# A change to a kernel

A Trainium2 kernel in raw Bass. Each change is traced through the code before it is run; then its result is given, and at the end why.

## The inputs

From the reference program:

~~~python
kernel_name = 'mk_hybrid_d1_jaxref_r4_8a3b77'
~~~

The reference program's inputs, by name, type and shape:

~~~text
L0_attn_a_x: float32 [8, 1024, 256]
L0_attn_a_Wq: float32 [256, 256]
L0_attn_a_Wk: float32 [256, 256]
L0_attn_a_Wv: float32 [256, 256]
L0_attn_a_Wo: float32 [256, 256]
L0_attn_b_maa_x: float32 [256]
L0_attn_b_maa_w: float32 [256]
L0_attn_b_maa_k: float32 [256]
L0_attn_b_maa_v: float32 [256]
L0_attn_b_maa_r: float32 [256]
L0_attn_b_maa_g: float32 [256]
L0_attn_b_maa_w1: float32 [256, 160]
L0_attn_b_maa_w2: float32 [5, 32, 256]
L0_attn_b_Wr: float32 [256, 256]
L0_attn_b_Wk: float32 [256, 256]
L0_attn_b_Wv: float32 [256, 256]
L0_attn_b_Wo: float32 [256, 256]
L0_attn_b_gate_w1: float32 [256, 64]
L0_attn_b_gate_w2: float32 [64, 256]
L0_attn_b_time_decay: float32 [256]
L0_attn_b_decay_w1: float32 [256, 64]
L0_attn_b_decay_w2: float32 [64, 256]
L0_attn_b_u: float32 [4, 64]
L0_attn_b_ln_g: float32 [256]
L0_attn_b_ln_b: float32 [256]
L0_ffn_w_gate: int32 [768, 256]
L0_ffn_w_up: int32 [768, 256]
L0_ffn_w_down: int32 [256, 768]
~~~

## The kernel

This version passes the check below. Parts that the changes do not touch are left out, as marked.

~~~python
import concourse.bass as bass
from concourse import mybir
from contextlib import ExitStack
NB, T, D = 8, 1024, 256
NT = T // 128
HALF = 512
NC = D // 128
NH, DH = 16, 16
HG = 4
NG = NH // HG
HID = 768
NM = HID // 128
DMIX, NMIX = 32, 5
DLOW = 64
WH = 64
# ... lines 16 to 20 left out
LEVELS = 7
# ... lines 22 to 45 left out
def psum_plan():
    p = []
    def add(kind, n, who):
# ... lines 49 to 100 left out
PLAN = psum_plan()
NTH = {(kind, i): n for n, (kind, i, _) in enumerate(PLAN)}
_seen = {"act": 0, "dve": 0}
RANK = []
# ... lines 105 to 107 left out
def build(nc, x_in, w_at, cs, b_vec, b_mat, ffn_w, consts, out, stop_after=None):
# ... lines 109 to 112 left out
    with ctx:
# ... lines 114 to 116 left out
        def sem(name):
            s = ctx.enter_context(nc.semaphore(name))
            sems.append(s)
            return s
# ... lines 121 to 123 left out
        xn = attn[:, :, :, :].rearrange("p i g t -> p i (g t)")[:, :, 0:D]
# ... lines 125 to 137 left out
        lng = sb("lng", [128, 2, D])
# ... lines 139 to 155 left out
        gmv = sb("gmv", [128, 2, 8, 2])
        grs = sb("grs", [128, 2, 8])
# ... lines 158 to 160 left out
        at = [0]
        def take(n, dt=f32, first=None):
            if first is not None:
                at[0] = first
            a = arena[:, at[0]:at[0] + n]
            at[0] += n
            assert at[0] <= ARENA, at[0]
            return a if dt == f32 else a.bitcast(dt)
# ... lines 169 to 183 left out
        at[0] = 0
# ... lines 185 to 189 left out
        wlow = part("wlow", [128, 1, 2 * NC * HID + NM * D])
        wgul = wlow[:, 0, 0:2 * NC * HID].rearrange("p (c n) -> p c n", c=NC)
        wdl = wlow[:, 0, 2 * NC * HID:].rearrange("p (m n) -> p m n", m=NM)
        tb = take(1024).rearrange("p (f t) -> p f t", f=2)
        ub = take(1024).rearrange("p (f t) -> p f t", f=2)
        hb = take(1024).rearrange("p (f t) -> p f t", f=2)
        def ct(a):
            return a.rearrange("p (c t) -> p c t", c=NC)
        xx_f = take(2048, f32, 0)
        xx, zT = ct(xx_f), ct(xx_f)
        xxx_f = take(2048)
        xxx, kn = ct(xxx_f), xxx_f.rearrange("p (c n i) -> p c n i", c=NC, n=NT)
        lora_f = take(2048)
        lora, S = ct(lora_f), lora_f[:, 0:1024].rearrange("p (c n j) -> p c n j", c=NC, n=NT)
        xf_f = take(4096)
        xf = xf_f.rearrange("p (b c t) -> p b c t", b=2, c=NC)
        A = xf_f.rearrange("p (c n h t) -> p c n h t", c=NC, n=NT, h=2)
        th = take(1024)
        wdec = ct(take(2048))
        kk = ct(take(2048))
        ku = ct(take(2048))
# ... lines 211 to 217 stand in the diff
        s_w = sem("weights_loaded")
        s_cast = sem("weights_cast")
        s_zero = sem("consts_zeroed")
        s_split = sem("weights_split")
        s_low = sem("weights_low_stored")
        s_flag = sem("flag_moved")
        filled = sem("psum_filled")
        act_emptied = sem("act_emptied")
        dve_emptied = sem("dve_emptied")
        x_loaded = [sem(f"x_loaded{i}") for i in (0, 1)]
        arena_set = sem("arena_set")
# ... lines 229 to 252 left out
        x_high = [sem("x_high1"), sem("x_high3")]
        h_high = [sem("h_high1"), sem("h_high3")]
        h_low = [sem("h_low1"), sem("h_low3")]
        wlow_loaded = [sem("wlow_loaded1"), sem("wlow_loaded3")]
        xx_done = sem("xx_done")
# ... lines 258 to 264 stand in the diff
        q_updated = sem("q_updated")
        k_updated = sem("k_updated")
        s_zeroed = sem("s_zeroed")
        s_chain = sem("s_chain")
        gn_stat = sem("gn_stat")
        gn_aggr = sem("gn_aggr")
        gn_eps = sem("gn_eps")
        gn_rstd = sem("gn_rstd")
        gn_lng = sem("gn_lng")
# ... lines 274 to 279 stand in the diff
            eng.wait_ge(filled, NTH[kind, i] + 1)
        def wait_emptied(eng, kind, i):
            n = NTH[kind, i]
            eng.wait_ge(emptied[PLAN[n][2]], RANK[n])
        def wait_bank(eng, kind, i):
            n = NTH[kind, i] - RING
            if n >= 0:
                eng.wait_ge(emptied[PLAN[n][2]], RANK[n])
        NW = 2 * NC * HID + NM * D
        WF_AT = 22 * 1024
        with nc.Block() as block:
            @block.sync
            def _(sp):
                def load(dst, src):
                    sp.dma_start(dst, src).then_inc(s_w, 16)
                for k, w in enumerate(w_at[0:3]):
                    load(wqkv[:, :, D * k:D * k + D], w.rearrange("(c p) n -> p c n", p=128))
# ... lines 297 to 301 left out
                for k in range(4):
                    load(bm[:, :, D * k:D * k + D], b_mat[k].rearrange("(c p) n -> p c n", p=128))
# ... lines 304 to 312 left out
                for k in range(2):
                    load(lng[:, k, :], b_vec[1 + k].partition_broadcast(128))
# ... lines 315 to 338 left out
            def _(dve):
# ... lines 340 to 342 left out
                gate, up = (wf[:, NC * HID * r:NC * HID * (r + 1)].rearrange("p (c n) -> p c n", c=NC) for r in (0, 1))
# ... lines 344 to 350 left out
                dve.tensor_tensor(wgul[:, :, 0:HID], gate, wgu[:, :, 0:HID].bitcast(f32), ALU.subtract).then_inc(s_split, 1)
# ... lines 352 to 364 left out
        with nc.Fori(0, NB) as b:
            with nc.Block() as block:
                @block.sync
                def _(sp):
# ... lines 369 to 372 left out
                    for m in (0, 1):
                        heads = slice(8 * m, 8 * m + 8)
# ... lines 375 to 406 left out
                def _(pool):
# ... lines 408 to 411 left out
                    def ln_scale(k, f):
                        pool.wait_ge(ln_aggr[k], 4 * f + 4)
                        v = mv[:, 4 * f:4 * f + 4, 1:2].rearrange("p i a -> p (i a)")
                        pool.tensor_scalar(v, v, 1e-5, 1.0, ALU.add, ALU.mult).then_inc(ln_eps[k], 1)
# ... lines 416 to 440 left out
                    def ffn(s):
                        for e in range(2 * NM):
                            f, m = e // NM, e % NM
                            cols = slice(HALF * f, HALF * f + HALF)
# ... lines 445 to 447 left out
                    def over_sums(g):
                        for f in (0, 1):
# ... lines 450 to 452 left out
                            pool.tensor_tensor(a, a, sumT[:, f, :].rearrange("p (i t) -> p i t", i=4),
                                               ALU.mult).then_inc(attn_normed, 1)
# ... lines 455 to 460 left out
                        if g and u == NORM_AT:
                            over_sums(g - 1)
                    over_sums(NG - 1)
                    ln_scale(1, 0)
                    ln_scale(1, 1)
# ... lines 466 to 475 stand in the diff
                        a = xf[:, n // 4 % 2, c, HALF * f:HALF * f + HALF]
                        pool.tensor_tensor(a, a, xT[:, c, 1 + HALF * f:1 + HALF * f + HALF], ALU.add).then_inc(mix_added, 1)
                    wait_emptied(pool, "w", 3)
                    src, at_, n = wdec, 0, 512
                    for l in range(LEVELS):
# ... lines 481 to 484 left out
                        pool.tensor_tensor(dst, s2[:, :, :, 0], s2[:, :, :, 1], ALU.mult).then_inc(tot_done, 1)
                        src, at_, n = dst, at_ + n, n // 2
                    wait_filled(pool, "vb", 3)
                    pool.memset(A, 0.0).then_inc(a_zeroed, 1)
                    pool.memset(S[:, :, 0, :], 0.0).then_inc(s_zeroed, 1)
                    for l in range(LEVELS):
                        m = 1 << l
                        tm = wdec if l == 0 else tot[:, :, 1024 - 1024 // (m // 2) // 1:1024 - 1024 // m // 1 + 0]
                        for c in range(NC):
                            wait_filled(pool, "level", 4 * l + 2 * c + 1)
                            kv = kk[:, c, :].rearrange("p (n a m) -> p n a m", a=2, m=m)[:, :, 0, :]
                            w = tm[:, c, :].rearrange("p (n a) -> p n a", a=2)[:, :, 1:2].broadcast_to([128, 512 // m, m])
                            if l:
                                pool.wait_ge(k_updated, 2 * (l - 1) + c + 1)
                            pool.tensor_tensor(kv, kv, w, ALU.mult).then_inc(k_updated, 1)
                    for n in range(4):
                        pool.wait_ge(gn_aggr, 8 * n + 8)
                        v = gmv[:, n % 2, :, 1:2].rearrange("p i a -> p (i a)")
                        pool.tensor_scalar(v, v, 0.00064, 1.0, ALU.add, ALU.mult).then_inc(gn_eps, 1)
                        pool.wait_ge(gn_eps, n + 1)
# ... lines 505 to 518 stand in the diff
                @block.scalar
                def _(act):
                    def copy_xT(k, ns=range(4)):
                        for n in ns:
                            f, c = n // 2, n % 2
                            wait_filled(act, f"ln{k}", n)
                            act.activation(xT[:, c, 1 + HALF * f:1 + HALF * f + HALF], bank(f"ln{k}", n)[:, :],
                                           ACT.Copy).then_inc(act_emptied, 1)
                    copy_xT(0)
                    def mid(e):
                        act.wait_ge(rem_done, e + 1)
                        m, f, q = e // 4, e // 2 % 2, e % 2
                        act.activation(spl[:, m, q, 1, HALF * f:HALF * f + HALF].rearrange("p (a n) -> p a n", a=2),
                                       ta[e % 4], ACT.Copy).then_inc(mid_done, 1)
                    def high(e):
                        m, f, q = e // 4, e // 2 % 2, e % 2
                        act.wait_ge(roped, e + 1)
                        act.activation(spl[:, m, q, 0, HALF * f:HALF * f + HALF].rearrange("p (a n) -> p a n", a=2),
                                       ta[e % 4], ACT.Copy).then_inc(hi_done, 1)
                        if e % 4:
                            mid(e - 1)
                    def v_out(n):
                        wait_filled(act, "v", n)
                        act.activation(vp[:, 2 * n:2 * n + 2, :, 0:DH],
                                       bank("v", n)[:, :].rearrange("p (i h d) -> p i h d", i=2, h=NH),
                                       ACT.Copy).then_inc(act_emptied, 1)
# ... lines 545 to 553 left out
                    def pv_out(g):
                        act.wait_ge(pv_units, (g + 1) * len(UNITS))
                        for f in (0, 1):
                            act.activation(attn[:, 4 * f:4 * f + 4, g, :],
                                           PB[6 + f][:, :].rearrange("p (i t) -> p i t", i=4),
                                           ACT.Copy).then_inc(pv_copied, 1)
# ... lines 560 to 574 left out
                    def ffn(k, s):
                        def x_parts(ns):
                            for n in ns:
                                f, c = n // 2, n % 2
                                wait_filled(act, f"ln{k}", n)
                                act.activation(xh[:, c, HALF * f:HALF * f + HALF], bank(f"ln{k}", n)[:, :],
                                               ACT.Copy).then_inc(x_high[s], 1)
                        def h_part(e):
                            f, m = e // NM, e % NM
                            wait_emptied(act, f"gu{k}", 2 * e + 1)
                            act.activation(hh[:, m, HALF * f:HALF * f + HALF], hb[:, e % 2, :],
                                           ACT.Copy).then_inc(h_high[s], 1)
# ... lines 587 to 610 left out
                                           ACT.Tanh).then_inc(act_emptied, 1)
                    for n in range(4):
                        c, f = n % 2, n // 2
                        w = wdec[:, c, HALF * f:HALF * f + HALF]
                        wait_filled(act, "w", n)
# ... lines 616 to 627 stand in the diff
                        act.activation(gt[:, 2 * n:2 * n + 2, :], bank("g", n)[:, :].rearrange("p (i n) -> p i n", i=2),
                                       ACT.Copy).then_inc(act_emptied, 1)
                    for n in range(4):
                        c, f = n % 2, n // 2
                        wait_filled(act, "k", n)
                        act.activation(kk[:, c, HALF * f:HALF * f + HALF], bank("k", n)[:, :],
                                       ACT.Copy).then_inc(act_emptied, 1)
                    for n in range(4):
                        wait_filled(act, "vb", n)
                        act.activation(vt[:, 2 * n:2 * n + 2, :], bank("vb", n)[:, :].rearrange("p (i n) -> p i n", i=2),
                                       ACT.Copy).then_inc(act_emptied, 1)
                    for n in range(4):
                        wait_filled(act, "kt", n)
                        act.activation(kn[:, n // 2, 4 * (n % 2):4 * (n % 2) + 4, :],
                                       bank("kt", n)[:, :].rearrange("p (n i) -> p n i", n=4),
                                       ACT.Copy).then_inc(act_emptied, 1)
                    for n in range(4):
                        f, c = n // 2, n % 2
                        wait_filled(act, "zt", n)
                        act.activation(zT[:, c, HALF * f:HALF * f + HALF], bank("zt", n)[:, :],
                                       ACT.Copy).then_inc(act_emptied, 1)
                    ffn(3, 1)
                @block.vector
                def _(dve):
                    def ln_tile(k, i):
                        dve.bn_stats(stats[:, i, :], xres[:, i, :]).then_inc(ln_stat[k], 1)
                    def ln_half(k, f):
# ... lines 655 to 659 left out
                        for i in range(4 * f, 4 * f + 4):
                            dve.tensor_scalar(xn[:, i, :], xres[:, i, :], mv[:, i, 0:1], rstd[:, i:i + 1],
                                              ALU.subtract, ALU.mult).then_inc(ln_out[k], 1)
                    def residual(kind, n, s, scale=None):
                        wait_filled(dve, kind, n)
                        a = xres[:, 2 * n:2 * n + 2, :].rearrange("p i c -> p (i c)")
                        if scale is None:
                            dve.tensor_tensor(a, bank(kind, n)[:, :], a, ALU.add).then_inc(dve_emptied, 1)
                        else:
                            dve.scalar_tensor_tensor(out=a, in0=bank(kind, n)[:, :], scalar=scale, in1=a,
                                                     op0=ALU.mult, op1=ALU.add).then_inc(dve_emptied, 1)
                        dve.wait_ge(dve_emptied, RANK[NTH[kind, n]])
# ... lines 672 to 682 left out
                    def rotary(e):
# ... lines 684 to 693 left out
                        dve.tensor_tensor(main, ps, cos, ALU.mult).then_inc(dve_emptied, 1)
                        dve.wait_ge(rot_chain, 2 * e + 1)
                        dve.tensor_tensor(turned, turned, sin, ALU.mult).then_inc(rot_chain, 1)
                        wait_emptied(dve, "qk", e)
                        dve.wait_ge(rot_chain, 2 * e + 2)
                        dve.tensor_tensor(main, main, turned, ALU.add).then_inc(roped, 1)
                    for e in range(8):
                        rotary(e)
                    def max_piece(g, k):
                        h, (i, s0, n, col) = max_item_of(k)
                        wait_filled(dve, "max", g * NPC + k)
                        dve.reduce_max(mxp[:, g % 2, h, col:col + 1], bank("max", g * NPC + k)[:, 0:n],
                                       axis=AX.X).then_inc(dve_emptied, 1)
# ... lines 707 to 726 left out
                    def aug_out(g):
# ... lines 728 to 730 left out
                        dve.tensor_copy(augT[:, g % 2, :], bank("aug", g)[0:96, 0:64].bitcast(bf16)).then_inc(dve_emptied, 1)
                    for g in range(NG):
# ... lines 733 to 738 left out
                        dve.wait_ge(dve_emptied, RANK[NTH["max", g * NPC + NPC - 1]])
# ... lines 740 to 742 left out
                        dve.tensor_scalar(aug[:, 0, :, :], mg[:, :, 0:8], -1.0, None, ALU.mult).then_inc(aug_chain, 1)
                        dve.wait_ge(aug_chain, 6 * g + 2)
                        dve.scalar_tensor_tensor(out=af, in0=mg[:, :, 0:8], scalar=-1.0, in1=aug[:, 0, :, :],
                                                 op0=ALU.mult, op1=ALU.subtract).then_inc(aug_chain, 1)
# ... lines 747 to 756 left out
                    def x_low(k, s, ns):
                        for n in ns:
# ... lines 759 to 761 left out
                            dve.tensor_tensor(xl[:, c, cols], bank(f"ln{k}", n)[:, :], xh[:, c, cols].bitcast(f32),
                                              ALU.subtract).then_inc(dve_emptied, 1)
# ... lines 764 to 767 left out
                    def ffn(k, s):
                        def down(n):
                            residual(f"dn{k}", n, k, 0.5 * S8 * S8 * S8)
                        for e in range(2 * NM):
# ... lines 772 to 775 left out
                            dve.scalar_tensor_tensor(out=u, in0=tb[:, e % 2, :], scalar=1.0,
                                                     in1=bank(f"gu{k}", 2 * e)[:, :], op0=ALU.add,
                                                     op1=ALU.mult).then_inc(dve_emptied, 1)
                            wait_filled(dve, f"gu{k}", 2 * e + 1)
                            dve.wait_ge(dve_emptied, RANK[NTH[f"gu{k}", 2 * e]])
                            if e >= 2:
                                dve.wait_ge(h_low[s], e - 1)
                            dve.tensor_tensor(hb[:, e % 2, :], bank(f"gu{k}", 2 * e + 1)[:, :], u,
                                              ALU.mult).then_inc(dve_emptied, 1)
                            dve.wait_ge(dve_emptied, RANK[NTH[f"gu{k}", 2 * e + 1]])
# ... lines 786 to 791 left out
                    def differences(n):
                        f, c = n // 2, n % 2
                        cols = slice(HALF * f, HALF * f + HALF)
# ... lines 795 to 798 left out
                        dve.scalar_tensor_tensor(out=xxx[:, c, cols], in0=xx[:, c, cols], scalar=vec[:, 0, c:c + 1],
                                                 in1=now, op0=ALU.mult, op1=ALU.add).then_inc(xxx_done, 1)
                    def mixed(n):
                        mi, f, c = n // 4, n // 2 % 2, n % 2
                        cols = slice(HALF * f, HALF * f + HALF)
# ... lines 804 to 811 left out
                        dve.scalar_tensor_tensor(out=xf[:, mi % 2, c, cols], in0=bank("mix", n)[:, :],
                                                 scalar=vec[:, 1 + fi, c:c + 1], in1=xx[:, c, cols],
                                                 op0=ALU.add, op1=ALU.mult).then_inc(dve_emptied, 1)
# ... lines 815 to 820 left out
                    mixed(1)
                    for n in range(2, 4 * NMIX):
                        mixed(n)
                    for c in range(NC):
                        wait_emptied(dve, "k", 2 + c)
# ... lines 826 to 834 stand in the diff
                    for l in range(LEVELS):
# ... lines 836 to 856 stand in the diff
                            n = 2 * c + ch // 4
                            wait_filled(dve, "kv", n)
                            if ch:
                                dve.wait_ge(s_chain, 2 * (ch - 1) + c + 1)
                            kv = bank("kv", n)[:, WH * (ch % 4):WH * (ch % 4) + WH]
                            dve.scalar_tensor_tensor(out=S[:, c, ch + 1, :], in0=S[:, c, ch, :],
                                                     scalar=tot[:, c, 1008 + ch:1009 + ch], in1=kv,
                                                     op0=ALU.mult, op1=ALU.add).then_inc(s_chain, 1)
                            if ch in (3, NT - 2):
                                dve.wait_ge(s_chain, 2 * ch + c + 1)
                                dve.engine_nop().then_inc(dve_emptied, 1)
                    for n in range(4):
                        wait_filled(dve, "y", n)
                        if n >= 2:
                            dve.wait_ge(gn_chain, 3 * (n - 2) + 1)
                        ps = bank("y", n)[:, :].rearrange("p (a j) -> p a j", j=WH)
                        for a in range(8):
                            dve.bn_stats(gst[:, a, :], ps[:, a, :]).then_inc(gn_stat, 1)
                        dve.wait_ge(gn_stat, 8 * n + 8)
# ... lines 876 to 888 stand in the diff
                        residual("ob", n, 2)
                    ffn(3, 1)
                @block.tensor
                def _(pe):
                    mm = pe.matmul
                    def transpose_x(k, ns=range(4)):
                        for n in ns:
                            f, c = n // 2, n % 2
                            wait_bank(pe, f"ln{k}", n)
                            for j in range(4):
                                i = 4 * f + j
                                pe.wait_ge(ln_out[k], i + 1)
                                last = pe.transpose(bank(f"ln{k}", n)[:, 128 * j:128 * j + 128],
                                                    xn[:, i, 128 * c:128 * c + 128], ident[:, :])
                            last.then_inc(filled, 1)
# ... lines 904 to 907 left out
                    def qk_item(e):
# ... lines 909 to 911 left out
                        w0 = D * q + 128 * m
                        for c in range(NC):
                            last = mm(bank("qk", e)[:, :], wqkv[:, c, w0:w0 + 128], xcols(c, f),
                                      start=(c == 0), stop=(c == NC - 1))
                        last.then_inc(filled, 1)
                    def v_item(n):
                        wait_bank(pe, "v", n)
                        for a in (0, 1):
                            for c in range(NC):
                                last = mm(bank("v", n)[:, D * a:D * a + D], xtile(c, 2 * n + a), wqkv[:, c, 2 * D:3 * D],
                                          start=(c == 0), stop=(c == NC - 1))
                        last.then_inc(filled, 1)
                    def max_item(g, k):
# ... lines 925 to 928 left out
                        diag = s0 + n == 128 * (i + 1)
# ... lines 930 to 933 left out
                        last.then_inc(filled, 1)
                    def score_item(g, k):
# ... lines 936 to 941 left out
                        mm(ps[:, 0:n], kst[0:AUG + 3, h, 128 * j:128 * j + 128], qst[0:AUG + 3, h, t0:t0 + n],
                           start=True, stop=True).then_inc(filled, 1)
# ... lines 944 to 965 left out
                    for t in range(NSC + DELAY):
# ... lines 967 to 970 left out
                        if NPC <= t < NSC + NPC and t % NPC == AUG_AT:
# ... lines 972 to 974 left out
                            pe.transpose(bank("aug", g)[0:96, 0:64].bitcast(bf16),
                                         aug[:, :, :, :].rearrange("p r h i -> p (r h i)"), identb[:, :]).then_inc(filled, 1)
# ... lines 977 to 996 left out
                    for n in range(4):
                        pe.wait_ge(attn_normed, 2 * NG - 1 + n // 2)
                        out_proj(n, 0, (NG - 1,))
                        out_proj(n, 1, range(NG)).then_inc(filled, 1)
                        if n == 2:
                            transpose_x(1, (0, 1))
                    def ffn(k, s, general):
# ... lines 1004 to 1007 left out
                        def down(n):
# ... lines 1009 to 1015 left out
                            last.then_inc(filled, 1)
                        if general:
                            pe.wait_ge(wlow_loaded[s], 16)
                        for f in (0, 1):
                            cols = slice(HALF * f, HALF * f + HALF)
                            wait_emptied(pe, f"ln{k}", 2 * f + 1)
                            for e in range(2 * NM):
# ... lines 1023 to 1027 left out
                                products(bank(f"gu{k}", 2 * NM * f + e)[:, :],
                                         [(w[:, c, rows], x[:, c, cols]) for c in range(NC)
                                          for w in ((wgu, wgul) if general else (wgu,)) for x in (xh, xl)]
                                         ).then_inc(filled, 1)
# ... lines 1032 to 1044 left out
                    def mix_item(mi, q):
# ... lines 1046 to 1049 left out
                        mm(bank("mix", n)[:, :], mw2[:, fi, 128 * co:128 * co + 128],
                           lora[:, fi // 4, HALF * f:HALF * f + HALF], start=True, stop=True).then_inc(filled, 1)
                    for n in range(4):
# ... lines 1053 to 1062 left out
                        last.then_inc(filled, 1)
                    def hidden(kind, r, w0, slot, n0):
                        for f in (0, 1):
# ... lines 1066 to 1070 left out
                            last.then_inc(filled, 1)
                    def channel_major(kind, w0, slot, n0):
                        for n in range(4):
# ... lines 1074 to 1076 left out
                            for c in range(NC):
                                last = mm(bank(kind, n)[:, :], bm[:, c, w0 + 128 * co:w0 + 128 * co + 128],
                                          xf[:, slot, c, HALF * f:HALF * f + HALF], start=(c == 0), stop=(c == NC - 1))
                            last.then_inc(filled, 1)
                    for mi in range(NMIX):
# ... lines 1082 to 1087 left out
                        if mi == 3:
                            for n in range(4):
# ... lines 1090 to 1092 left out
                                mm(bank("w", n)[:, :], low2[:, 1, 128 * co:128 * co + 128],
                                   th[:, HALF * f:HALF * f + HALF], start=True, stop=True).then_inc(filled, 1)
                            channel_major("r", 0, 0, 2)
                        if mi == 4:
                            for n in range(4):
                                wait_bank(pe, "g", n)
                                for a in (0, 1):
                                    last = mm(bank("g", n)[:, D * a:D * a + D], th[:, 128 * (2 * n + a):128 * (2 * n + a) + 128],
                                              low2[:, 0, :], start=True, stop=True)
                                last.then_inc(filled, 1)
                            channel_major("k", D, 1, 3)
                            for n in range(4):
                                pe.wait_ge(mix_added, 16 + 2 * (n // 2) + 2)
                                wait_bank(pe, "vb", n)
                                for a in (0, 1):
                                    i = 2 * n + a
                                    for c in range(NC):
                                        last = mm(bank("vb", n)[:, D * a:D * a + D], xf[:, 0, c, 128 * i:128 * i + 128],
# ... lines 1111 to 1141 stand in the diff
                        wait_bank(pe, "kt", n)
                        for a in range(4):
                            ch = 4 * (n % 2) + a
                            last = pe.transpose(bank("kt", n)[:, 128 * a:128 * a + 128], kk[:, c, 128 * ch:128 * ch + 128],
                                                ident[:, :])
                        last.then_inc(filled, 1)
                    for n in KV_ORDER:
# ... lines 1149 to 1151 left out
                        for a in range(4 if n % 2 == 0 else 3):
                            ch = 4 * (n % 2) + a
                            for h in (0, 1):
                                last = mm(bank("kv", n)[64 * h:64 * h + 64, WH * a:WH * a + WH],
                                          kn[:, c, ch, 64 * h:64 * h + 64], vt[:, ch, 128 * c + WH * h:128 * c + WH * h + WH],
# ... lines 1157 to 1175 stand in the diff
                            n = 2 * f + c
                            wait_bank(pe, "zt", n)
                            for j in range(4):
                                last = pe.transpose(bank("zt", n)[:, 128 * j:128 * j + 128],
                                                    xn[:, 4 * f + j, 128 * c:128 * c + 128], ident[:, :])
                            last.then_inc(filled, 1)
                        wait_emptied(pe, "zt", 2 * f + 1)
                        for n in (2 * f, 2 * f + 1):
                            wait_bank(pe, "ob", n)
                            for a in (0, 1):
                                i = 2 * n + a
                                for c in range(NC):
                                    last = mm(bank("ob", n)[:, D * a:D * a + D], zT[:, c, 128 * i:128 * i + 128],
                                              bm[:, c, 3 * D:4 * D], start=(c == 0), stop=(c == NC - 1))
                            last.then_inc(filled, 1)
# ... lines 1191 to 1238 left out
~~~

## The check

Each version is built for the chip and then run in the instruction-level simulator with its race detector on. The run must end, and the outputs must be finite and agree with the reference within bounds. A version can fail by a data race, a semaphore race, a deadlock, NaN or inf, wrong values, a read of memory that it has not written, or a refusal by the build. The simulator fills memory that was never written with NaN and refuses most reads of bytes that still belong to an earlier tile. The race detector takes semaphore waits and drains, with what follows from them, as order. Queue order serves between TensorE's matmuls and transposes, except in the row-tile case below; on another engine it does not order a compute instruction's write after an earlier compute instruction's read, whatever the distance. It also counts as data races, when nothing orders them, two engines on one PSUM bank and 32-partition quadrant, reads included; two matmuls from different row tiles of one tiling mode into one bank and quadrant; and two Pool instructions in which different Q7 cores both read or both write the same 16 partitions, the cores being counted from each operand's start partition. A wait on an engine's compute instruction covers its earlier compute instructions. Most reads of SBUF or PSUM bytes last written under another tensor's name are refused, padding included.

## Change 1, to the kernel above

~~~diff
--- before.py
+++ after.py
@@ -211,7 +211,7 @@
         tot = ct(take(2048))
         vt = take(2048).rearrange("p (i n) -> p i n", i=NT)
         gt = take(2048).rearrange("p (i n) -> p i n", i=NT)
-        qd = take(4096).rearrange("p (c h t) -> p c h t", c=NC, h=2)
+        qc = ct(take(2048))
         parts = nc.dram_tensor("parts", (2, 2, 3, DH, NH // 2, T), bf16).ap()
         wlow_dram = nc.dram_tensor("wlow_dram", (128, 2 * NC * HID + NM * D), f32).ap()
         PB = [ctx.enter_context(nc.psum_tensor(f"PB{i}", [128, 512], f32)) for i in range(8)]
@@ -258,7 +258,6 @@
         xxx_done = sem("xxx_done")
         mix_added = sem("mix_added")
         decay_exp = sem("decay_exp")
-        qd_zeroed = sem("qd_zeroed")
         a_zeroed = sem("a_zeroed")
         ku_done = sem("ku_done")
         tot_done = sem("tot_done")
@@ -274,6 +273,13 @@
         gn_chain = sem("gn_chain")
         stored = sem("stored")
         emptied = {"act": act_emptied, "dve": dve_emptied}
+        def gn_views(n):
+            q, h = n // 2, n % 2
+            def heads(a):
+                return a.rearrange("p i (c h j) -> p i c h j", h=2, j=WH)[:, :, :, h, :]
+            i = slice(4 * q, 4 * q + 4)
+            return (heads(xn[:, i, :]), heads(lng[:, 0:1, :].broadcast_to([128, 4, D])),
+                    heads(lng[:, 1:2, :].broadcast_to([128, 4, D])), heads(gt[:, i, :]))
         def bank(kind, i):
             return PB[NTH[kind, i] % RING]
         def wait_filled(eng, kind, i):
@@ -466,10 +472,6 @@
                     ffn(0)
                     ln_scale(2, 0)
                     ln_scale(2, 1)
-                    pool.memset(qd[0:64, :, 1, :], 0.0).then_inc(qd_zeroed, 1)
-                    pool.wait_ge(qd_zeroed, 1)
-                    pool.memset(qd[64:128, :, 0, :], 0.0).then_inc(qd_zeroed, 1)
-                    pool.wait_ge(qd_zeroed, 2)
                     for n in range(4 * NMIX):
                         c, f = n % 2, n // 2 % 2
                         wait_emptied(pool, "mix", n)
@@ -505,14 +507,13 @@
                         pool.tensor_tensor(grs[:, n % 2, :], v, half_neg[:, :], ALU.pow).then_inc(gn_rstd, 1)
                         pool.wait_ge(gn_rstd, n + 1)
                         pool.wait_ge(gn_lng, n + 1)
-                        z = xn[:, 2 * n:2 * n + 2, :]
-                        zh = z.rearrange("p i (h j) -> p i h j", j=WH)
-                        r = grs[:, n % 2, :].rearrange("p (i h a) -> p i h a", i=2, a=1).broadcast_to([128, 2, 4, WH])
-                        pool.tensor_tensor(zh, zh, r, ALU.mult).then_inc(gn_chain, 1)
+                        z, gain, shift, gate = gn_views(n)
+                        r = grs[:, n % 2, :].rearrange("p (i c a) -> p i c a", i=4, a=1).broadcast_to([128, 4, NC, WH])
+                        pool.tensor_tensor(z, z, r, ALU.mult).then_inc(gn_chain, 1)
                         pool.wait_ge(gn_chain, 3 * n + 1)
-                        pool.tensor_tensor(z, z, lng[:, 1:2, :].broadcast_to([128, 2, D]), ALU.add).then_inc(gn_chain, 1)
+                        pool.tensor_tensor(z, z, shift, ALU.add).then_inc(gn_chain, 1)
                         pool.wait_ge(gn_chain, 3 * n + 2)
-                        pool.tensor_tensor(z, z, gt[:, 2 * n:2 * n + 2, :], ALU.mult).then_inc(gn_chain, 1)
+                        pool.tensor_tensor(z, z, gate, ALU.mult).then_inc(gn_chain, 1)
                     ln_scale(3, 0)
                     ln_scale(3, 1)
                     ffn(1)
@@ -616,12 +617,10 @@
                         act.activation(w, bank("w", n)[:, :], ACT.Exp, bias=vec[:, 6, c:c + 1]).then_inc(decay_exp, 1)
                         act.wait_ge(decay_exp, n + 1)
                         act.activation(w, w, ACT.Exp, scale=-1.0).then_inc(act_emptied, 1)
-                    act.wait_ge(qd_zeroed, 2)
                     for n in range(4):
                         c, f = n % 2, n // 2
                         wait_filled(act, "r", n)
-                        act.activation(qd[0:64, c, 0, HALF * f:HALF * f + HALF], bank("r", n)[0:64, :], ACT.Copy)
-                        act.activation(qd[64:128, c, 1, HALF * f:HALF * f + HALF], bank("r", n)[64:128, :],
+                        act.activation(qc[:, c, HALF * f:HALF * f + HALF], bank("r", n)[:, :],
                                        ACT.Copy).then_inc(act_emptied, 1)
                     for n in range(4):
                         wait_filled(act, "g", n)
@@ -826,9 +825,9 @@
                         dve.tensor_scalar(ku[:, c, :], kk[:, c, :], vec[:, 7, c:c + 1], None, ALU.mult).then_inc(ku_done, 1)
                     dve.wait_ge(a_zeroed, 1)
                     for n in range(8):
-                        c, q = n // 4, n % 4
+                        c, q, h = n // 4, n // 2 % 2, n % 2
                         wait_filled(dve, "diag", n)
-                        a = A[:, c, 2 * q:2 * q + 2, :, :].rearrange("p n h t -> p (n h) t")
+                        a = A[:, c, 4 * q:4 * q + 4, h, :]
                         dve.copy_predicated(a, dmask[:, :].rearrange("p (a t) -> p a t", a=1).broadcast_to([128, 4, 128]),
                                             bank("diag", n)[:, :].rearrange("p (a t) -> p a t", a=4)).then_inc(dve_emptied, 1)
                     dve.wait_ge(tot_done, LEVELS)
@@ -836,21 +835,19 @@
                         m = 1 << l
                         tm = wdec if l == 0 else tot[:, :, 1024 - 1024 // (m // 2):1024 - 1024 // m]
                         for c in range(NC):
-                            for q in (0, 1):
-                                n = 4 * l + 2 * c + q
-                                wait_filled(dve, "level", n)
-                                dve.wait_ge(dve_emptied, RANK[NTH["level", n - 4] if l else NTH["diag", 7]])
-                                a = A[:, c, 4 * q:4 * q + 4, :, :].rearrange("p n h (b s m) -> p (n h) b s m", s=2, m=m)[:, :, :, 1, :]
+                            n = 4 * l + 2 * c
+                            wait_filled(dve, "level", n + 1)
+                            qv = qc[:, c, :].rearrange("p (n s m) -> p n s m", s=2, m=m)[:, :, 1, :]
+                            w = tm[:, c, :].rearrange("p (n s) -> p n s", s=2)[:, :, 0:1].broadcast_to([128, 512 // m, m])
+                            if l:
+                                dve.wait_ge(q_updated, 2 * (l - 1) + c + 1)
+                            dve.tensor_tensor(qv, qv, w, ALU.mult).then_inc(q_updated, 1)
+                            for h in (0, 1):
+                                dve.wait_ge(dve_emptied, RANK[NTH["level", n + h - 4] if l else NTH["diag", 7]])
+                                a = A[:, c, :, h, :].rearrange("p n (b s m) -> p n b s m", s=2, m=m)[:, :, :, 1, :]
                                 mk = lmask[:, l:l + 1, :].broadcast_to([128, 8, 64]).rearrange("p a (b m) -> p a b m", m=m)
-                                dve.copy_predicated(a, mk, bank("level", n)[:, :].rearrange("p (a b m) -> p a b m", a=8, m=m)
+                                dve.copy_predicated(a, mk, bank("level", n + h)[:, :].rearrange("p (a b m) -> p a b m", a=8, m=m)
                                                     ).then_inc(dve_emptied, 1)
-                            for h in (0, 1):
-                                p = slice(64 * h, 64 * h + 64)
-                                qv = qd[p, c, h, :].rearrange("p (n s m) -> p n s m", s=2, m=m)[:, :, 1, :]
-                                w = tm[p, c, :].rearrange("p (n s) -> p n s", s=2)[:, :, 0:1].broadcast_to([64, 512 // m, m])
-                                if l:
-                                    dve.wait_ge(q_updated, 4 * (l - 1) + 2 * c + h + 1)
-                                dve.tensor_tensor(qv, qv, w, ALU.mult).then_inc(q_updated, 1)
                     dve.wait_ge(s_zeroed, 1)
                     for ch in range(NT - 1):
                         for c in range(NC):
@@ -876,13 +873,12 @@
                         for a in range(8):
                             dve.bn_aggr(gmv[:, n % 2, a, :], gst[:, a, :]).then_inc(gn_aggr, 1)
                         dve.wait_ge(gn_aggr, 8 * n + 8)
-                        z = xn[:, 2 * n:2 * n + 2, :]
-                        dve.tensor_tensor(z.rearrange("p i (h j) -> p i h j", j=WH),
-                                          bank("y", n)[:, :].rearrange("p (i h j) -> p i h j", i=2, j=WH),
-                                          gmv[:, n % 2, :, 0:1].rearrange("p (i h) a -> p i h a", i=2).broadcast_to([128, 2, 4, WH]),
+                        z, gain, shift, gate = gn_views(n)
+                        dve.tensor_tensor(z, bank("y", n)[:, :].rearrange("p (i c j) -> p i c j", i=4, j=WH),
+                                          gmv[:, n % 2, :, 0:1].rearrange("p (i c) a -> p i c a", i=4).broadcast_to([128, 4, NC, WH]),
                                           ALU.subtract).then_inc(dve_emptied, 1)
                         dve.wait_ge(dve_emptied, RANK[NTH["y", n]])
-                        dve.tensor_tensor(z, z, lng[:, 0:1, :].broadcast_to([128, 2, D]), ALU.mult).then_inc(gn_lng, 1)
+                        dve.tensor_tensor(z, z, gain, ALU.mult).then_inc(gn_lng, 1)
                     for n in range(4):
                         if n == 3:
                             x_low(3, 1, (0, 1))
@@ -1111,31 +1107,36 @@
                                                   bm[:, c, 2 * D:3 * D], start=(c == 0), stop=(c == NC - 1))
                                 last.then_inc(filled, 1)
                     wait_emptied(pe, "r", 3)
-                    for n in range(8):
-                        c, q = n // 4, n % 4
+                    for n in range(0, 8, 2):
+                        c, q = n // 4, n // 2 % 2
                         pe.wait_ge(ku_done, c + 1)
                         wait_bank(pe, "diag", n)
-                        for a in (0, 1):
-                            ch = 2 * q + a
-                            last = mm(bank("diag", n)[:, 256 * a:256 * a + 256].rearrange("p (h t) -> p h t", h=2),
-                                      ku[:, c, 128 * ch:128 * ch + 128], qd[:, c, :, 128 * ch:128 * ch + 128],
-                                      start=True, stop=True)
-                        last.then_inc(filled, 1)
+                        wait_bank(pe, "diag", n + 1)
+                        for a in range(4):
+                            ch = 4 * q + a
+                            for h in (0, 1):
+                                r = slice(64 * h, 64 * h + 64)
+                                last = mm(bank("diag", n + h)[:, 128 * a:128 * a + 128], ku[r, c, 128 * ch:128 * ch + 128],
+                                          qc[r, c, 128 * ch:128 * ch + 128], start=True, stop=True)
+                                if a == 3:
+                                    last.then_inc(filled, 1)
                     for l in range(LEVELS):
                         m = 1 << l
                         for c in range(NC):
-                            for q in (0, 1):
-                                n = 4 * l + 2 * c + q
-                                if l:
-                                    pe.wait_ge(q_updated, 4 * (l - 1) + 2 * c + 2)
-                                    pe.wait_ge(k_updated, 2 * (l - 1) + c + 1)
-                                wait_bank(pe, "level", n)
-                                for a in range(4):
-                                    ch = 4 * q + a
-                                    rhs = qd[:, c, :, 128 * ch:128 * ch + 128].rearrange("p h (b s m) -> p h b s m", s=2, m=m)[:, :, :, 1, :]
-                                    last = mm(bank("level", n)[:, 128 * a:128 * a + 128].rearrange("p (h b m) -> p h b m", h=2, m=m),
-                                              kk[:, c, 128 * ch:128 * ch + 128], rhs, start=True, stop=True)
-                                last.then_inc(filled, 1)
+                            n = 4 * l + 2 * c
+                            if l:
+                                pe.wait_ge(q_updated, 2 * (l - 1) + c + 1)
+                                pe.wait_ge(k_updated, 2 * (l - 1) + c + 1)
+                            wait_bank(pe, "level", n)
+                            wait_bank(pe, "level", n + 1)
+                            for ch in range(NT):
+                                for h in (0, 1):
+                                    r = slice(64 * h, 64 * h + 64)
+                                    rhs = qc[r, c, 128 * ch:128 * ch + 128].rearrange("p (b s m) -> p b s m", s=2, m=m)[:, :, 1, :]
+                                    last = mm(bank("level", n + h)[:, 64 * ch:64 * ch + 64].rearrange("p (b m) -> p b m", m=m),
+                                              kk[r, c, 128 * ch:128 * ch + 128], rhs, start=True, stop=True)
+                                    if ch == NT - 1:
+                                        last.then_inc(filled, 1)
                     for n in range(4):
                         c = n // 2
                         pe.wait_ge(k_updated, 2 * (LEVELS - 1) + c + 1)
@@ -1157,19 +1158,25 @@
                                           start=True, stop=True)
                         last.then_inc(filled, 1)
                     wait_emptied(pe, "level", LEVELS * 4 - 1)
-                    pe.wait_ge(q_updated, 4 * LEVELS)
-                    for n in range(4):
-                        wait_bank(pe, "y", n)
-                        pe.wait_ge(s_chain, 2 * (2 * n + 1))
-                        for a in (0, 1):
-                            ch = 2 * n + a
-                            for hd in range(4):
-                                c, h = hd // 2, hd % 2
-                                o = bank("y", n)[:, D * a + WH * hd:D * a + WH * hd + WH]
-                                last = mm(o, A[:, c, ch, h, :], vt[:, ch, WH * hd:WH * hd + WH], start=True, stop=(ch == 0))
-                                if ch:
-                                    last = mm(o, qd[:, c, h, 128 * ch:128 * ch + 128], S[:, c, ch, :], start=False, stop=True)
-                        last.then_inc(filled, 1)
+                    pe.wait_ge(q_updated, 2 * LEVELS)
+                    for q in (0, 1):
+                        wait_bank(pe, "y", 2 * q)
+                        wait_bank(pe, "y", 2 * q + 1)
+                        for a in range(4):
+                            ch = 4 * q + a
+                            if ch:
+                                pe.wait_ge(s_chain, 2 * ch)
+                            for c in range(NC):
+                                o = [bank("y", 2 * q + h)[:, 128 * a + WH * c:128 * a + WH * c + WH] for h in (0, 1)]
+                                for h in (0, 1):
+                                    last = mm(o[h], A[:, c, ch, h, :], vt[:, ch, 128 * c + WH * h:128 * c + WH * h + WH],
+                                              start=True, stop=(ch == 0))
+                                for h in (0, 1):
+                                    r = slice(64 * h, 64 * h + 64)
+                                    if ch:
+                                        last = mm(o[h], qc[r, c, 128 * ch:128 * ch + 128], S[r, c, ch, :], start=False, stop=True)
+                                    if a == 3 and c == NC - 1:
+                                        last.then_inc(filled, 1)
                     for f in (0, 1):
                         pe.wait_ge(gn_chain, 6 * f + 6)
                         for c in range(NC):
~~~

### Trace

1. Hunks in order.
- Arena: `qd` (4096 words) becomes `qc` (2048 words, `[128, c, 1024]`).
- Semaphores: `qd_zeroed` goes.
- `gn_views(n)`: views of `xn`, `lng`, `gt` with q = n//2, h = n%2.
- Pool: the two `qd` memsets and their waits go; the group norm uses the new views.
- ACT: one 128-partition copy of bank "r" into `qc`; its wait on `qd_zeroed` goes.
- DVE diag: `A[:, c, 4q:4q+4, h, :]`.
- DVE levels: `q_updated` counts 2 per level instead of 4; one bank per head h.
- DVE group norm: banks "y" are read as (i c j).
- PE diag, level, y: 64-row contractions, row half h into bank n+h; waits recounted.

2. Arena and `qc` first writes. `qc` takes words 23552 to 25600, shrinking the footprint. ACT writes `qc[:, c, HALF*f:HALF*f+HALF]` for n = 0..3 with c = n%2, f = n//2, so all 2×1024 columns on all 128 partitions are written. PE runs `wait_emptied(pe, "r", 3)` before diag, which covers the earlier three copies. No zero halves are needed, since every reader takes either `qc[r, ...]` or an elementwise view of all rows.

3. Removed waits. Did `qd_zeroed` also order ACT's write after older Pool use of those arena bytes? ACT now writes after `wait_filled(act, "r", n)`. The r matmuls read `xf`, which Pool completes with `mix_added`, issued after `ffn(0)` and `ln_scale(2, ...)`. The wait line of `channel_major` is left out, but its k/vb sibling shows `pe.wait_ge(mix_added, ...)`, and PE's and DVE's FFN work precedes r in the same chains. `gt`, in the neighbouring words, is written by ACT under the same kind of wait, with no memset before it. Nothing printed leaves an older access open.

4. Diag indices. PE n = 0,2,4,6: c = n//4, q = n//2%2. For n = 6: c = 1, q = 1, ch = 4..7; h = 0 goes to diag 6, h = 1 to diag 7, columns 128a. DVE for n = 7: c = 1, q = 1, h = 1, target `A[:, 1, 4:8, 1, :]`, bank viewed as 4×128. These agree. The contraction over rows 64h..64h+63 equals the old one with zeros in the other half.

5. Row tiles and banks. Rows 0-63 and 64-127 are different row tiles of one mode. Do two of them meet in one bank? In diag and level, h selects bank n+h; consecutive PLAN entries have different slots provided that RING exceeds 1. Both `wait_bank` calls precede the first matmul, and a bank's reuse by another row tile is after its emptying. No collision there. Operand starts 0 and 64 are legal row tile positions in the Trainium skill's TensorE page.

6. `filled` increments. Diag n's increment is at a = 3, h = 0 and diag n+1's at h = 1, adjacent instructions from different row tiles. Could the second arrive first and release a reader of bank n early? The TensorE page of the Trainium skill says matmuls start and end in program order, also for packed row tiles. The check takes a wait on an engine's compute instruction as covering its earlier compute instructions. The count therefore stays in PLAN order. A detector treating completions across row tiles as unordered would object; that residue remains as a risk for diag and y, whose readers wait per bank. Level readers wait for n+1, which needs both.

7. Levels. For l = 0, c = 0: PE fills level 0 and 1, eight chunks of 64 columns each. DVE waits for n+1 = 1, then multiplies the s = 1 columns of `qc`, so both row tiles have finished reading. `q_updated` becomes 1. For l = 3, c = 1: previous updates are 7; DVE and PE wait for 2·2+1+1 = 6, the (2, 1) update, as needed. For l = 6, c = 1: the total ends at 14, and PE later waits for `2 * LEVELS` = 14.

Pool waits for level 4l+2c+1 before changing `kk`, again both heads. PE waits for `k_updated` with unchanged numbers.

8. Level mask copy. The bank holds (ch, b, m); the DVE view is `(a b m)` with a = 8, and the target `A[:, c, :, h, :]` gives [128, 8, b, m] for s = 1. At m = 64, b = 1: 8×1×64 = 512. The wait for n+h-4 is the previous level of the same c and h, so the same slice `A[:, c, :, h, :]`; for l = 0 it is diag 7. DVE empties in the old order n, n+1, so RANK holds. Three free dimensions: the target is no longer mergeable (256, 2m, 1). The Trainium skill describes operands with up to 4-D layouts and three 3-D patterns for tensor_tensor; this fits.

9. Factor view: `tm` at l = 1 is 512 words, n = 256 = 512//2. At l = 6 it is `tot[:, :, 992:1008]`, 16 words, n = 8 = 512//64. Both DVE inputs start at partition 0.

10. y accumulation. For one c: A(h=0) with start into bank y 2q, A(h=1) into y 2q+1, then `qc` rows of h into o[h] without start. In bank y 2q the order is A(c=0), qc(c=0), A(c=1), qc(c=1). A start clears the whole bank's written bits, but the earlier group is complete, so nothing pending is lost. The intermediate A(h=1) touches the other bank.

Is A then qc ordered? The A matmul uses all 128 rows and overlaps both row tiles, and is in another tiling mode; queue order serves. Only row tile h accumulates into bank h, so two row tiles of one mode never share a bank.

11. y waits. For ch = 1 PE waits for `s_chain` 2: the updates for ch index 0, c = 0 and 1, which wrote `S[:, :, 1, :]`. For ch = 7: 14, and DVE makes 7×2 = 14. S is produced from kv filled before y, so no cycle arises. Chunk 0 has no second matmul and carries stop; increments occur at a = 3, c = 1, where ch is 3 or 7, so `last` is the qc matmul of the proper h. `S[r, c, ch, :]` rows 64h hold head h as kv wrote them.

12. Group norm. Bank y n has columns 128a + 64c + j, read as (i c j). `heads` selects channel 128c + 64h + j of tiles 4q..4q+3, matching `vt`'s head order. `gmv` and `grs` index a = 2i + c, consistently. Do n = 0 and n = 1 overlap in `xn`? They take alternate 64-column blocks, disjoint bytes, so DVE's n = 1 write and Pool's n = 0 work do not meet.

PE waits for `gn_chain` 6 before zt f = 0: n = 0 and 1 done, which are both heads of tiles 0..3, exactly what it transposes. For f = 1 it waits for 12. DVE reuse of `gmv` keeps `3 * (n - 2) + 1`. Pool operands all start at partition 0, with each core on its own lanes.

13. PSUM ring. Pairs need n+1-RING emptied before n is filled. DVE waiting for level n+1 before emptying n needs only banks older than the pair. RING is on a left-out line; `PB[6 + f]` being used aside suggests six, and any value of four or more is enough for y.

14. Forecast. No fault was found. The riskiest new access is the pair of row tiles writing "diag", "level" and "y"; it closes with `bank("y", 2 * q + h)` and its siblings, which give each row tile its own bank. The remaining doubt is how the detector treats `filled` increments across row tiles. A pass is expected.

Verdict before the run: it passes the check (chance of passing: 80 in 100).

### Result

The version passed the check. It also gave the right result on a Trainium2 chip.

## Why change 1 passed

A near version failed with a data race:

~~~text
PsumBankConflict: PSUM bank conflict (core 0): PE WRITE(PB2) and the earlier PE WRITE(PB2) both use PSUM bank 2, partitions 0-31, and nothing orders them: the earlier instruction is PE instruction #1398 and engine PE is only synchronized with PE instructions through #1380. PSUM collision: two Tensor Engine matmuls from different row tiles (stationary operands at SBUF partitions 0 and 64, tiling mode 64x128) write the same PSUM bank quadrant (partitions 0-127 and 0-127) without ordering. The PE array runs different row tiles of one tiling mode concurrently; on trn2 this is NRT error 1004 (PSUM_COLLISION) at 4 or more fp32 columns per matmul and silently wrong sums at 1-2 columns.
[cut]
~~~

From that version to this one:

~~~diff
--- before.py
+++ after.py
@@ -274,4 +274,11 @@
         stored = sem("stored")
         emptied = {"act": act_emptied, "dve": dve_emptied}
+        def gn_views(n):
+            q, h = n // 2, n % 2
+            def heads(a):
+                return a.rearrange("p i (c h j) -> p i c h j", h=2, j=WH)[:, :, :, h, :]
+            i = slice(4 * q, 4 * q + 4)
+            return (heads(xn[:, i, :]), heads(lng[:, 0:1, :].broadcast_to([128, 4, D])),
+                    heads(lng[:, 1:2, :].broadcast_to([128, 4, D])), heads(gt[:, i, :]))
         def bank(kind, i):
             return PB[NTH[kind, i] % RING]
@@ -501,12 +508,11 @@
                         pool.wait_ge(gn_rstd, n + 1)
                         pool.wait_ge(gn_lng, n + 1)
-                        z = xn[:, 2 * n:2 * n + 2, :]
-                        zh = z.rearrange("p i (h j) -> p i h j", j=WH)
-                        r = grs[:, n % 2, :].rearrange("p (i h a) -> p i h a", i=2, a=1).broadcast_to([128, 2, 4, WH])
-                        pool.tensor_tensor(zh, zh, r, ALU.mult).then_inc(gn_chain, 1)
+                        z, gain, shift, gate = gn_views(n)
+                        r = grs[:, n % 2, :].rearrange("p (i c a) -> p i c a", i=4, a=1).broadcast_to([128, 4, NC, WH])
+                        pool.tensor_tensor(z, z, r, ALU.mult).then_inc(gn_chain, 1)
                         pool.wait_ge(gn_chain, 3 * n + 1)
-                        pool.tensor_tensor(z, z, lng[:, 1:2, :].broadcast_to([128, 2, D]), ALU.add).then_inc(gn_chain, 1)
+                        pool.tensor_tensor(z, z, shift, ALU.add).then_inc(gn_chain, 1)
                         pool.wait_ge(gn_chain, 3 * n + 2)
-                        pool.tensor_tensor(z, z, gt[:, 2 * n:2 * n + 2, :], ALU.mult).then_inc(gn_chain, 1)
+                        pool.tensor_tensor(z, z, gate, ALU.mult).then_inc(gn_chain, 1)
                     ln_scale(3, 0)
                     ln_scale(3, 1)
@@ -868,11 +874,10 @@
                             dve.bn_aggr(gmv[:, n % 2, a, :], gst[:, a, :]).then_inc(gn_aggr, 1)
                         dve.wait_ge(gn_aggr, 8 * n + 8)
-                        z = xn[:, 2 * n:2 * n + 2, :]
-                        dve.tensor_tensor(z.rearrange("p i (h j) -> p i h j", j=WH),
-                                          bank("y", n)[:, :].rearrange("p (i h j) -> p i h j", i=2, j=WH),
-                                          gmv[:, n % 2, :, 0:1].rearrange("p (i h) a -> p i h a", i=2).broadcast_to([128, 2, 4, WH]),
+                        z, gain, shift, gate = gn_views(n)
+                        dve.tensor_tensor(z, bank("y", n)[:, :].rearrange("p (i c j) -> p i c j", i=4, j=WH),
+                                          gmv[:, n % 2, :, 0:1].rearrange("p (i c) a -> p i c a", i=4).broadcast_to([128, 4, NC, WH]),
                                           ALU.subtract).then_inc(dve_emptied, 1)
                         dve.wait_ge(dve_emptied, RANK[NTH["y", n]])
-                        dve.tensor_tensor(z, z, lng[:, 0:1, :].broadcast_to([128, 2, D]), ALU.mult).then_inc(gn_lng, 1)
+                        dve.tensor_tensor(z, z, gain, ALU.mult).then_inc(gn_lng, 1)
                     for n in range(4):
                         if n == 3:
@@ -1155,17 +1160,22 @@
                     wait_emptied(pe, "level", LEVELS * 4 - 1)
                     pe.wait_ge(q_updated, 2 * LEVELS)
-                    for n in range(4):
-                        wait_bank(pe, "y", n)
-                        pe.wait_ge(s_chain, 2 * (2 * n + 1))
-                        for a in (0, 1):
-                            ch = 2 * n + a
-                            for hd in range(4):
-                                c, h = hd // 2, hd % 2
-                                o = bank("y", n)[:, D * a + WH * hd:D * a + WH * hd + WH]
-                                last = mm(o, A[:, c, ch, h, :], vt[:, ch, WH * hd:WH * hd + WH], start=True, stop=(ch == 0))
-                                if ch:
+                    for q in (0, 1):
+                        wait_bank(pe, "y", 2 * q)
+                        wait_bank(pe, "y", 2 * q + 1)
+                        for a in range(4):
+                            ch = 4 * q + a
+                            if ch:
+                                pe.wait_ge(s_chain, 2 * ch)
+                            for c in range(NC):
+                                o = [bank("y", 2 * q + h)[:, 128 * a + WH * c:128 * a + WH * c + WH] for h in (0, 1)]
+                                for h in (0, 1):
+                                    last = mm(o[h], A[:, c, ch, h, :], vt[:, ch, 128 * c + WH * h:128 * c + WH * h + WH],
+                                              start=True, stop=(ch == 0))
+                                for h in (0, 1):
                                     r = slice(64 * h, 64 * h + 64)
-                                    last = mm(o, qc[r, c, 128 * ch:128 * ch + 128], S[r, c, ch, :], start=False, stop=True)
-                        last.then_inc(filled, 1)
+                                    if ch:
+                                        last = mm(o[h], qc[r, c, 128 * ch:128 * ch + 128], S[r, c, ch, :], start=False, stop=True)
+                                    if a == 3 and c == NC - 1:
+                                        last.then_inc(filled, 1)
                     for f in (0, 1):
                         pe.wait_ge(gn_chain, 6 * f + 6)
~~~

The change cuts the 128-row contractions over the half-zero `qd` into 64-row ones, `qc[r, c, ...]`, with operands at partitions 0 and 64. Those are two row tiles of one tiling mode. The easiest place to break was the y product, where both heads of a chunk used to go into one bank.

What keeps it right is `o = [bank("y", 2 * q + h)[...] for h in (0, 1)]`: row half h writes only bank `2 * q + h`. "diag" and "level" do likewise with `bank("diag", n + h)` and `bank("level", n + h)`.

The near version kept `o = bank("y", n)[:, D * a + WH * hd:...]` while already using `qc[r, c, ...]` and `S[r, c, ch, :]`, so h = 0 and h = 1 wrote the same bank. Its message names stationary operands at partitions 0 and 64, mode 64x128, and PB2. That the pair is the two y matmuls is likely: the product loop that differs is this one, and the message prints only an instruction number. The full-row `A[:, c, ch, h, :]` matmul between them did not count as order there.

Pairing heads by bank changes a bank's columns to (i c j), which `gn_views` follows on DVE and Pool. The rule comes from the message and the PSUM page of the Trainium skill.

The trace in hindsight. The forecast was right. Steps 5 and 10 decided it: one bank per row half.

Step 10 is right that only row tile h accumulates into bank h, but its words "overlaps both row tiles, and is in another tiling mode; queue order serves" need care: they hold for A against qc, and the near version shows that the detector does not count such a matmul as order between two row tiles around it.

Step 4's, 7's, 11's and 12's counts recount correctly: 14 for `q_updated`, 14 for `s_chain`, 6 and 12 for `gn_chain`.

Step 6's doubt about `filled` across row tiles is settled for the checker by the pass. Step 13 guessed RING, whose line is left out, from the printed `PB[6 + f]`, and step 3 rested on an unprinted wait.

To carry over. When a contraction is split into 64-row matmuls of one tiling mode at partitions 0 and 64, check that the two row halves never write one PSUM bank and quadrant without a wait or an explicit drain between them, and that every reader follows the new column order.
